# A change to a kernel

A Trainium2 kernel in raw Bass. Each change is traced through the code before it is run; then its result is given, and at the end why.

## The inputs

From the reference program:

~~~python
kernel_name = 'mk_vit_tower_d1_tok_img256_r4_ecae91'
~~~

The reference program's inputs, by name, type and shape:

~~~text
x: float32 [32, 64, 64, 1]
L0_tok_p_w: float32 [3, 32]
L0_tok_p_b: float32 [32]
L0_tok_fw1: float32 [4, 32, 32, 12, 12, 2]
L0_tok_fw2: float32 [4, 32, 32, 12, 12, 2]
L0_tok_w_w: float32 [4, 32, 32]
L0_tok_w_b: float32 [4, 32]
L0_tok_bn_g: float32 [4, 32]
L0_tok_bn_b: float32 [4, 32]
L0_tok_q_w: float32 [32, 1]
L0_tok_q_b: float32 [1]
L0_attn_W_qkv: float32 [192, 64]
L0_attn_b_qkv: float32 [192]
L0_attn_kln_w: float32 [16, 1, 4]
L0_attn_kln_b: float32 [16, 1, 4]
L0_attn_vln_w: float32 [16, 1, 4]
L0_attn_vln_b: float32 [16, 1, 4]
L0_attn_W_proj: float32 [64, 64]
L0_attn_b_proj: float32 [64]
L0_ffn_Wr: float32 [64, 64]
L0_ffn_br: float32 [64]
L0_ffn_W1: float32 [64, 64, 128]
L0_ffn_b1: float32 [64, 128]
L0_ffn_W2: float32 [64, 128, 64]
L0_ffn_b2: float32 [64, 64]
~~~

## The kernel

This version passes the check below. Parts that the changes do not touch are left out, as marked.

~~~python
import concourse.bass as bass
from concourse import mybir
from contextlib import ExitStack
import numpy as np
B, S, CH, LAYERS = 32, 64, 32, 4
QG, JN = 4, 8
KX, KY = 24, 12
KG = KX // QG
GM = KG * KY * 2
NPIX = S * S
CW = 512
NC = NPIX // CW
YF = KY * 2
XB = 4
EPS = 1e-5
# ... lines 16 to 21 left out
def constants():
# ... lines 23 to 64 left out
    mask = np.kron(np.eye(16), np.ones((4, 4))) / S
# ... lines 66 to 68 left out
    out = dict(tri=tri, pid=pid, fxs=fxs.reshape(128, 128), fyw=fyw.reshape(128, 64), txs=txs.reshape(128, 256), tyx=tyx.reshape(128, 128),
               ident=np.eye(128), avg=avg, grid=grid, mask=mask, iota=iota,
               f1=f1.reshape(128, 96), f2=f2.reshape(128, 24), gs=gs.reshape(12, GM), tyl=tyl.reshape(128, 128), txl=txl.reshape(128, 256))
    return {k: np.ascontiguousarray(v.astype(np.float32)) for k, v in out.items()}
def vit_tower(nc, x, lift_w, fw, w_w, scales, q_w, q_b, W_qkv, b_qkv, kln_w, kln_b, vln_w, vln_b,
              W_proj, b_proj, Wr, br, w_first, w_two, w_one, b2, c_tri, c_pid, c_fxs, c_fyw, c_txs, c_tyx, c_ident, c_avg, c_grid, c_mask, c_iota,
# ... lines 75 to 80 left out
    with ctx:
        def sb(name, shape, dt=fp32):
            return ctx.enter_context(nc.sbuf_tensor(name, shape, dt))
        def sem(name):
            return ctx.enter_context(nc.semaphore(name))
        big = sb("big", [128, JN, NPIX])
# ... lines 87 to 116 left out
        def tail(n, rows=128):
            pos[0] += n
            return flat[0:rows, pos[0] - n:pos[0]]
        TT = 16
        res = tail(1024)
        xn, xc, sq = tail(1024), tail(2048), tail(2048)
        red, red2, red3 = tail(512), tail(512), tail(512)
        kv = tail(2048)
        xt, rt = tail(2048, 65), tail(2048, 65)
        qt, kvm, ct = tail(2048, 64), tail(2048, 64), tail(2048, 64)
        gl, lg, comb = tail(1024), tail(1024), tail(1024)
        mx, ixf, gate = tail(128), tail(128), tail(64)
        acc = tail(1024)
        first, second, chosen = tail(1024), tail(1024), tail(512).bitcast(bf16)
        pos_ = xc[:, 0:1024]
        ntile, base = tail(64), tail(64)
# ... lines 133 to 138 stand in the diff
        yg = tail(1024).rearrange("p (s n) -> p s n", s=4)
        ysel = [gl, lg]
        assert pos[0] <= JN * NPIX
        wpos = [0]
# ... lines 143 to 149 stand in the diff
        w1_all = [pool_[:, 13312 + n * 128:13440 + n * 128] for n in range(EXPERTS // 2)]
        w2_all += [modes[:, 1024 + n * 65:1088 + n * 65] for n in range(SLOT_TILES - EXPERTS)]
        w1_all += [modes[:, 3104 + n * 128:3232 + n * 128] for n in range((SLOT_TILES - EXPERTS) // 2)]
        w12 = modes[:, 1024:3104].rearrange("p (n c) -> p n c", c=65)
        b1_first = modes[:, 5152:5216]
# ... lines 155 to 157 left out
        tri16 = tailw(64, 128).bitcast(bf16)
        wmean = tailw(32, 65)
# ... lines 160 to 182 left out
        PA, PB, PC, PD = [[p[:, 0:512], p[:, 512:1024]] for p in pairs]
# ... lines 184 to 192 left out
        v_free = sem("v_free")
# ... lines 194 to 211 left out
        tail_in, ones_set, tail_chain = sem("tail_in"), sem("ones_set"), sem("tail_chain")
        pixels_sent, res_in = [sem("pixels_sent0"), sem("pixels_sent1")], sem("res_in")
        xn_ready, xt_full, xt_ready = sem("xn_ready"), sem("xt_full"), sem("xt_ready")
        var_ready, std_ready, sq_ready = sem("var_ready"), sem("std_ready"), sem("sq_ready")
        kv_full, q_full, qt_ready, kv_taken, kv_ready = (sem("kv_full"), sem("q_full"), sem("qt_ready"),
# ... lines 217 to 223 stand in the diff
        texf_ready, texr_full, texp_ready, slot_ready = (sem("texf_ready"), sem("texr_full"), sem("texp_ready"),
                                                         sem("slot_ready"))
        scattered, scattered_rest = sem("scattered"), sem("scattered_rest")
        first_sent, wd_in = sem("first_sent"), [sem(f"wd_in{s}") for s in range((SLOT_TILES - EXPERTS) // 4)]
# ... lines 228 to 244 left out
        def _(sp):
# ... lines 246 to 253 left out
            sp.dma_start(liftr, lift_w[0:1, :].broadcast_to([24, CH])).then_inc(first_in, 16)
            sp.dma_start(ident[:, :], c_ident).then_inc(first_in, 16)
            sp.wait_ge(zeroed, 4)
            for g in range(QG):
                r = slice(g * CH, (g + 1) * CH)
# ... lines 259 to 265 left out
            def pixels(p, s):
# ... lines 267 to 273 left out
                for k in range(2):
                    for a in range(2):
                        for b in range(2):
                            c, r = s * 4 + k * 2 + b, (a * 2 + b) * 32
                            dst = pix[:, s, k * 512:(k + 1) * 512].rearrange("p (h n) -> p h n", h=2)
                            sp.dma_start(dst[r:r + 4], xv[2 * p + a, c]).then_inc(pix_in[s], 16)
                            if p == 0:
                                sp.dma_start(dst[r + 4:r + 7], gv[c]).then_inc(pix_in[s], 16)
            for i in range(4):
                load_weights(0, i)
            for q in range(QG):
                r = slice(q * CH, (q + 1) * CH)
# ... lines 286 to 291 left out
            for dst, src in ((fxs, c_fxs), (fyw, c_fyw), (txs, c_txs), (tyx, c_tyx), (avg, c_avg)):
                sp.dma_start(dst[:, :], src).then_inc(consts_in, 16)
            sp.dma_start(qb[:, :], q_b.rearrange("(a c) -> a c", a=1).broadcast_to([128, 1])).then_inc(consts_in, 16)
# ... lines 295 to 321 left out
            sp.dma_start(wlt, w_last).then_inc(low_in, 16)
            sp.dma_start(tyl, c_tyl).then_inc(low_in, 16)
            sp.wait_ge(v_full, 5)
            sp.dma_start(txl, c_txl).then_inc(low_in, 16)
# ... lines 326 to 332 stand in the diff
                sp.dma_start(lnwb[:, n * 64:(n + 1) * 64],
                             src.rearrange("h (a o) d -> a (h o d)", a=1).broadcast_to([128, 64])).then_inc(tail_in, 16)
            pv = pixels_out.rearrange("(q j) (h r n) -> r q j h n", q=QG, h=2, r=4)
            for j in range(JN):
                sp.wait_ge(b_free, B0 + LAYERS * BL - BF + j * 2 + 4)
                for r in range(4):
                    sp.dma_start(pv[r][:, j], proj[r * 32:r * 32 + QG, j, :, :]).then_inc(pixels_sent[j // 4], 16)
            for h in range(2):
                sp.wait_ge(pixels_sent[h], 256)
                for q in range(QG):
                    sp.dma_start(res[q * 32:(q + 1) * 32, h * 512:(h + 1) * 512].rearrange("p (j n) -> p j n", j=4),
                                 pixels_out[q * JN + h * 4:q * JN + h * 4 + 4].rearrange("j (xp n) -> xp j n", xp=32)).then_inc(res_in, 16)
            sp.wait_ge(low_full, 1)
            for n in range(4):
                sp.dma_start(pool_[:, 9216 + n * 2048:11264 + n * 2048], w_first[:, n * 2048:(n + 1) * 2048]).then_inc(first_sent, 16)
            sp.dma_start(b1_first, w_first[:, 8192:8256]).then_inc(first_sent, 16)
            def tokens(g):
                src = slots_x[g * 512:(g + 1) * 512, :].rearrange("(k p) n -> p k n", k=4)
                sp.dma_start(xg[:, g % XG, :].rearrange("p (k n) -> p k n", k=4), src).then_inc(xg_in[g % XG], 16)
# ... lines 352 to 355 left out
            def further(n):
                r, e = slice((n % 2) * 64, (n % 2 + 1) * 64), bass.ds(es[n], 1)
# ... lines 358 to 378 left out
        def _(pool):
# ... lines 380 to 391 left out
            pool.memset(big[:, 0, 0:nz], 0.0).then_inc(zeroed, 1)
            pool.wait_ge(zeroed, 5)
            for h in range(2):
                pool.dma_start(slots_x[h * SLOT_TILES * 64:(h + 1) * SLOT_TILES * 64, :].rearrange("(p r) n -> p (r n)", p=128),
# ... lines 396 to 402 stand in the diff
                pool.memset(dst, value).then_inc(ones_set, 1)
# ... lines 404 to 409 stand in the diff
                                            None).then_inc(scattered if k * TT + t < NMOST else scattered_rest, 16)
            for g in range(GROUPS):
                pool.wait_ge(yg_ready, g + 1)
                pool.dma_start(slots_y[g * 512:(g + 1) * 512, :].rearrange("(k p) n -> p k n", k=4),
# ... lines 414 to 417 left out
            for part, count in enumerate(PARTS):
                for _ in range(count):
                    for k in range(2):
                        pool.indirect_dma_start(ysel[k][:, t * 64:(t + 1) * 64], None, slots_y,
                                                bass.IndirectOffsetOnAxis(ap=slot[:, k * TT + t:k * TT + t + 1],
# ... lines 423 to 425 left out
        def _(act):
# ... lines 427 to 429 left out
            def forward(l):
                for n in range(JN * 4):
                    v = big[:, n // 4, (n % 4) * 1024:(n % 4 + 1) * 1024]
                    act.activation(v, v, ACT.Relu, bias=bn[:, 9:10], scale=bn[:, 8:9]).then_inc(v_ready, 1)
            def negate(l):
                for i in range(STEPS):
                    act.wait_ge(w_in[i % 4], (2 * l + 1 + i // 4 if i % 4 < 2 else l + 1) * 16)
                    w = wslot[i % 4].rearrange("p (m r o) -> p m r o", m=24, r=2)[:, :, 0, :]
                    act.activation(w, w, ACT.Copy, scale=bn[:, 14:15]).then_inc(w_ready, 1)
            def inverse(l):
                def u_out(p, c, a):
                    full, free, P = ((c_full, c_free, PC), (d_full, d_free, PD))[a]
                    act.wait_ge(full, C0 + l * CL + p * NC + c + 1)
                    dst = big[:, 2 * p + a, :].rearrange("p (h k n) -> p k h n", h=2, k=NC)[:, c]
                    act.activation(dst, P[c % 2].rearrange("p (h n) -> p h n", h=2), ACT.Identity,
# ... lines 445 to 460 left out
            def negate_last(i):
# ... lines 462 to 466 left out
                act.activation(w, w, ACT.Copy, scale=bn[:, 14:15]).then_inc(w_ready, 1)
            def mixed_out(k):
                y = vlow[k].rearrange("p (b n) -> p b n", n=32)
                for v in range(2):
                    o = (k % 3) * 1024 + v * 512
                    act.wait_ge(v_taken, 2 * k + v + 1)
                    act.activation(y[:, :, v * 12:v * 12 + 12], banks[:, o:o + 384].rearrange("p (x b) -> p b x", b=B),
                                   ACT.Copy).then_inc(v_copied, 1)
# ... lines 475 to 485 left out
            for j in range(0, JN):
                for h in range(2):
                    act.wait_ge(v_free, j * NC + h * 4 + 8)
                    act.activation(proj[:, j, h, :], PB[h][:, :], ACT.Identity, bias=qbias[:, 0:1]).then_inc(b_free, 1)
            def deviation(n, scale, bias):
                act.wait_ge(var_ready, n)
                act.activation(red3[:, 0:bias], red2[:, 0:bias], ACT.Sqrt, scale=scale).then_inc(std_ready, 1)
            def xt_out(n):
                for b in range(4):
                    act.wait_ge(xt_full, n * 4 + b + 1)
                    act.activation(xt[0:64, b * 512:(b + 1) * 512], (PB + PC)[b][0:64, :], ACT.Copy).then_inc(xt_ready, 1)
# ... lines 497 to 518 stand in the diff
                act.wait_ge(xg_turned, g + 1)
                if g > 1:
                    act.wait_ge(hid_full, g - 1)
                act.activation(xgt[:, g % 2, :], PA[g % 2][:, 0:256], ACT.Copy).then_inc(xgt_ready, 1)
            def units(g):
# ... lines 524 to 526 left out
                for k in (0, 2):
                    done = act.activation(hid[:, g % 2, k * 128:(k + 1) * 128], (PB, PD)[g % 2][0][:, k * 64:k * 64 + 128],
# ... lines 529 to 542 left out
        def _(dve):
            for s, n in ((a_free, 2), (b_free, 2), (c_free, 2), (d_free, 2), (v_free, 4)):
                dve.sem_inc(s, n)
            def forward(l):
                a0, b0 = A0 + l * AL, B0 + l * BL
                last = l == LAYERS - 2
                def turn(j, i):
# ... lines 550 to 555 left out
                def rows_out(j):
# ... lines 557 to 567 left out
                    dve.sem_inc(dx_ready, 1)
                def spectra_out(j):
# ... lines 570 to 572 left out
                    src = P[:, :].rearrange("p (h n) -> p h n", h=2)[:, :, 0:384].rearrange("p h (m c) -> p m h c", c=16)
                    dst = spec.rearrange("p k x (j q) -> p j q k x", q=QG)[:, j]
                    if not last:
                        dst = spec.rearrange("p k x (j g s i) -> p j s g i k x", g=2, s=2, i=2)[:, j // 2, j % 2]
                    dve.transpose(dst, src).then_inc(free, 1)
                for j in range(JN + 2):
                    for i in range(4 if j < JN else 0):
                        turn(j, i)
# ... lines 581 to 584 left out
            def mixing(l):
                dve.tensor_copy(cur[:, :], params[:, l, :]).then_inc(cur_ready, 1)
                for n, base in ((1, 1024), (0, 2560)):
                    dve.wait_ge(m_full, 2 * l + 1)
                    P = banks[:, base:base + 1536]
                    src = bass.AP(P.tensor, P.offset, [P.ap[0], [1, 64], [512, 2], [64, 16]])
                    dve.transpose(ysp[:, n].rearrange("p r c b -> p (r c) b"), src).then_inc(m_free, 1)
                dve.wait_ge(m_full, 2 * l + 2)
                for h in range(2):
                    for r in range(2):
                        P = banks[:, r * 32 + h * 16:r * 32 + h * 16 + 1024]
                        src = bass.AP(P.tensor, P.offset, [P.ap[0], [1, 16], [512, 2], [64, 16]])
                        dve.transpose(ysp[:, 2, r, h * 16:(h + 1) * 16, :], src).then_inc(m_free, 1)
            def inverse(l):
                def turn(p, h):
# ... lines 600 to 603 left out
                    P = banks[:, 2048:4096] if p == 0 and h == 0 else banks[:, 0:2048]
                    src = P.rearrange("p (g k n) -> p n k g", g=QG, k=8)
                    dst = zt[:, p % 2].rearrange("p x (q c) -> p c q x", q=QG)[:, h * 16:(h + 1) * 16]
                    dve.transpose(dst, src).then_inc(z_free, 1)
                def take(p, c, a):
                    dve.wait_ge((c_free, d_free)[a], C0 + l * CL + p * NC + c + 3)
                    src = big[:, 2 * p + a, :].rearrange("p (h k n) -> p k h n", h=2, k=NC)[:, c]
                    dve.bn_stats(stats[:, (2 * p + a) * NC + c, :], src).then_inc(stat_done, 1)
                turn(0, 0)
                turn(0, 1)
                for p in range(JN // 2):
                    for c in range(NC):
                        take(p, c, 0)
                        take(p, c, 1)
                        if c in (2, 5) and p < JN // 2 - 1:
                            turn(p + 1, c // 3)
            def norm(l):
                n = [0]
                def step(ins):
                    n[0] += 1
                    ins.then_inc(bn_chain, 1)
                    dve.wait_ge(bn_chain, l * 5 + n[0])
                dve.wait_ge(stat_done, (l + 1) * JN * NC)
                dve.sem_inc(dve_past, 1)
                dve.bn_aggr(bn[:, 0:2], stats[:, :, :]).then_inc(bn_mm, 1)
                dve.wait_ge(bn_mm, l * 4 + 2)
                step(dve.tensor_tensor(bn[:, 3:4], bn[:, 0:1], PD[0][:, 0:1], ALU.subtract))
# ... lines 631 to 633 left out
                dve.tensor_scalar(bn[:, 4:5], PD[1][:, 1:2], EPS, None, ALU.add).then_inc(bn_sq, 1)
                dve.wait_ge(bn_sq, 2 * l + 2)
                step(dve.reciprocal(bn[:, 6:7], bn[:, 5:6]))
                step(dve.tensor_tensor(bn[:, 8:9], bn[:, 6:7], cur[:, 129:130], ALU.mult))
                step(dve.scalar_tensor_tensor(bn[:, 9:10], bn[:, 2:3], bn[:, 8:9], cur[:, 130:131], ALU.mult, ALU.add))
                dve.sem_inc(bn_done, 1)
            dve.wait_ge(first_in, NFIRST)
            dve.tensor_tensor(lsel.rearrange("p (m c) -> p m c", m=24), liftr.unsqueeze(1).to_broadcast([24, 24, CH]),
                              ident[0:24, 0:24].unsqueeze(2).to_broadcast([24, 24, CH]), ALU.mult).then_inc(lsel_ready, 1)
            for n, (P, full, free, k) in enumerate(((PA, a_full, a_free, 0), (PA, a_full, a_free, 1),
                                                    (PB, b_full, b_free, 0), (PB, b_full, b_free, 1))):
                dve.wait_ge(full, k + 1)
                dst = xk.rearrange("p (f n a) -> p f n a", f=2 * KX, n=B // 2)[:, :, n * 4:(n + 1) * 4, :]
                dve.tensor_copy(dst, P[k][0:64, 0:384].rearrange("p (n f a) -> p f n a", n=4, f=2 * KX)).then_inc(free, 1)
            dve.wait_ge(d_full, 1)
            dve.tensor_copy(gsum, PD[0][:, 0:GM]).then_inc(d_free, 1)
            for h in range(2):
                dve.wait_ge(c_full, h + 1)
                dve.tensor_copy(xsp[:, h * 384:(h + 1) * 384], PC[h][0:24, 0:384]).then_inc(c_free, 1)
            dve.wait_ge(d_free, 3)
            for k in range(6):
                full, free, P = ((a_full, a_free, pairs[0]), (b_full, b_free, pairs[1]))[k % 2]
                dve.wait_ge(full, 2 + k // 2 + 1)
                src = P[:, :].rearrange("p (h n) -> p h n", h=2)[:, :, 0:384].rearrange("p h (x b) -> p h x b", b=B)
                g = gsum[:, k * KX:(k + 1) * KX].rearrange("p (h x) -> p h x", h=2).unsqueeze(3).to_broadcast([128, 2, 12, B])
                dve.tensor_tensor(spec[:, k, 0:KX, :].rearrange("p (h x) b -> p h x b", h=2), src, g, ALU.add).then_inc(free, 1)
# ... lines 660 to 662 left out
            dve.sem_inc(lmix_ready, 1)
# ... lines 664 to 686 left out
            for g in range(QG):
                r = slice(g * 32, (g + 1) * 32)
# ... lines 689 to 706 left out
            def line_sums():
                dve.wait_ge(v_copied, 2)
                then(dve.tensor_tensor(y0, vlow[0][0:64].rearrange("p (b n) -> p n b", n=32)[:, 0:KX, :], first_x, ALU.subtract))
# ... lines 710 to 717 left out
            def second_moment(dst, stat, tmp):
                then(dve.bn_aggr(spare[:, 368 + tmp:370 + tmp], stat))
                then(dve.scalar_tensor_tensor(col[dst], col[tmp], col[tmp], col[tmp + 1], ALU.mult, ALU.add))
# ... lines 721 to 723 left out
            dve.tensor_tensor(gw.rearrange("p (g o) -> p g o", g=QG), PD[1][0:32, 64:192].rearrange("p (g o) -> p g o", g=QG),
                              cur[0:32, 0:32].unsqueeze(1).to_broadcast([32, QG, 32]), ALU.mult).then_inc(t1_taken, 1)
# ... lines 726 to 738 left out
            then(dve.tensor_scalar(bn[:, 3:4], bn[:, 3:4], EPS, None, ALU.add))
# ... lines 740 to 742 left out
            then(dve.tensor_tensor(col[7], col[7], col[6], ALU.subtract))
# ... lines 744 to 756 left out
            then(dve.reciprocal(bn[:, 6:7], bn[:, 5:6]))
# ... lines 758 to 761 left out
            then(dve.tensor_tensor(bn[:, 9:10], cur[:, 130:131], bn[:, 7:8], ALU.subtract))
# ... lines 763 to 766 left out
            dve.tensor_copy(shift, bn[:, 9:10].to_broadcast([128, 128])).then_inc(q_prep, 1)
            dve.sem_inc(bn_done, 1)
# ... lines 769 to 772 left out
            dve.transpose(turned_p[:, 1024:1536], PC[0]).then_inc(p1_turned, 1)
            dve.wait_ge(p1_turned, 2)
            for r in range(2):
                src = turned_p.rearrange("p (k j m) -> p j m k", k=6, m=32)[:, :, r:r + 3:2]
                dve.tensor_copy(xlow[:, :, r, :].rearrange("p j (h k) -> p j h k", h=2), src).then_inc(p1_ready, 1)
# ... lines 778 to 781 left out
            def step(ins):
                n[0] += 1
                ins.then_inc(tail_chain, 1)
                dve.wait_ge(tail_chain, n[0])
            def spread(a, k):
# ... lines 787 to 797 stand in the diff
                step(dve.tensor_tensor(c, grouped(src, 64), spread(red[:, 0:TT], 64), ALU.subtract))
                step(dve.tensor_tensor(w, c, c, ALU.mult))
                step(dve.tensor_reduce(red2[:, 0:TT], w, mybir.AxisListType.X, ALU.add))
# ... lines 801 to 808 stand in the diff
            step(dve.tensor_scalar(wmean, wmean, 0.25, None, ALU.mult))
            step(dve.tensor_tensor(w4, w4, spread(wmean, 4), ALU.subtract))
            dve.wait_ge(res_in, 128)
            dve.wait_ge(low_full, 1)
# ... lines 813 to 856 stand in the diff
                for t in range(b * 8, b * 8 + 8):
                    top = dve.max_index(ixs[:, t * 8:t * 8 + 8], mx[:, t * 8:t * 8 + 8], lg[:, t * 64:t * 64 + 64])
                step(top)
            step(dve.tensor_copy(ixf, ixs[:, :]))
            m8, i8 = grouped(mx, 8), grouped(ixf, 8)
            it = iota.unsqueeze(1).to_broadcast([128, TT, 64])
            f3, s3, c3 = grouped(first, 64), grouped(second, 64), grouped(comb, 64)
            step(dve.tensor_tensor(f3, it, i8[:, :, 0:1].to_broadcast([128, TT, 64]), ALU.is_equal))
            step(dve.tensor_tensor(s3, it, i8[:, :, 1:2].to_broadcast([128, TT, 64]), ALU.is_equal))
            step(dve.tensor_tensor(chosen, first, second, ALU.add))
            dve.sem_inc(chosen_ready, 1)
            step(dve.tensor_tensor(gate[:, 0:16], m8[:, :, 1], m8[:, :, 0], ALU.subtract))
            dve.sem_inc(dif_ready, 1)
            step(dve.tensor_scalar(ixf, ixf, 128.0, None, ALU.mult))
            e8 = grouped(ixf, 8)
            dve.wait_ge(ones_set, 5)
            dve.wait_ge(tot_full, 1)
            step(dve.tensor_scalar(base, PC[0][:, 0:64], 1.0 / 128, -0.50390625, ALU.mult, ALU.add))
            step(dve.tensor_scalar(base, base, 12582912.0, None, ALU.add))
            step(dve.tensor_scalar(ntile, base, -12582912.0, 0.0, ALU.add, ALU.max))
            step(dve.tensor_copy(run[0][:, 64:128], ntile))
            for k in range(6):
                a, b = run[k % 2], run[(k + 1) % 2]
                step(dve.tensor_tensor(b[:, 64:128], a[:, 64:128], a[:, 64 - 2 ** k:128 - 2 ** k], ALU.add))
            ends = run[0][:, 64:128]
            step(dve.tensor_tensor(base, ends, ntile, ALU.subtract))
            step(dve.tensor_tensor(base, base, iota, ALU.subtract))
            step(dve.tensor_scalar(base, base, 128.0, float((EXPERTS - 1) * 128), ALU.mult, ALU.add))
            dve.wait_ge(pos_full, 1)
            step(dve.scalar_tensor_tensor(grouped(sq[:, 0:1024], 64), grouped(pairs[1], 64), 128.0,
                                          base.unsqueeze(1).to_broadcast([128, TT, 64]), ALU.is_ge, ALU.mult))
            step(dve.tensor_tensor(pos_, pairs[1], sq[:, 0:1024], ALU.add))
            for n_, hot in enumerate((first, second)):
                step(dve.tensor_tensor(sq[:, 0:1024], pos_, hot, ALU.mult))
                s_ = slice(n_ * TT, (n_ + 1) * TT)
                step(dve.tensor_reduce(slotf[:, s_], grouped(sq[:, 0:1024], 64), mybir.AxisListType.X, ALU.add))
                step(dve.tensor_tensor(slotf[:, s_], slotf[:, s_], e8[:, :, n_], ALU.add))
                dve.tensor_copy(slot[:, s_], slotf[:, s_]).then_inc(slot_ready, 1)
            step(dve.tensor_scalar(sq[:, 0:64], ends, pid[:, 0:1], None, ALU.is_le))
            step(dve.tensor_reduce(texf, sq[:, 0:64], mybir.AxisListType.X, ALU.add))
            step(dve.tensor_scalar(texf, texf, float(EXPERTS - 1), None, ALU.min))
            dve.sem_inc(texf_ready, 1)
# ... lines 899 to 902 left out
            step(dve.reciprocal(gate[:, 48:64], gate[:, 32:48]))
            step(dve.tensor_tensor(gate[:, 32:48], gate[:, 16:32], gate[:, 48:64], ALU.mult))
            step(dve.tensor_tensor(f3, f3, spread(gate[:, 48:64], 64), ALU.mult))
            step(dve.tensor_tensor(s3, s3, spread(gate[:, 32:48], 64), ALU.mult))
            step(dve.tensor_tensor(comb, first, second, ALU.add))
            dve.sem_inc(comb_ready, 1)
            def units(g):
# ... lines 910 to 912 left out
                for k in (1, 3):
                    done = dve.tensor_scalar(hid[:, g % 2, k * 128:(k + 1) * 128], (PB, PD)[g % 2][1][:, k * 64 - 64:k * 64 + 64],
                                             b1_all[4 * g + k], 0.0, ALU.add, ALU.max)
                done.then_inc(odd_ready, 1)
            def outputs(g):
# ... lines 918 to 920 left out
                dve.tensor_copy(yg[:, g % 4, :], PC[g % 2][:, 0:256]).then_inc(yg_ready, 1)
# ... lines 922 to 929 left out
            for b in range(4):
                dve.wait_ge(ct_full, b + 1)
                dve.tensor_copy(ct[:, b * 512:(b + 1) * 512], (PB + PC)[b][0:64, :]).then_inc(ct_ready, 1)
            for b in range(2):
                dve.wait_ge(bias_full, b + 1)
                s_ = slice(b * 512, (b + 1) * 512)
                step(dve.tensor_tensor(acc[:, s_], PD[b][:, :], res[:, s_], ALU.add))
            t = 0
            for part, count in enumerate(PARTS):
                s_, t0 = slice(t * 64, (t + count) * 64), t
                dve.wait_ge(gathered[part], count * 32)
                for k, g0 in ((0, 48), (1, 32)):
                    y = grouped(ysel[k][:, s_], 64)
                    step(dve.tensor_tensor(y, y, spread(gate[:, g0 + t0:g0 + t0 + count], 64), ALU.mult))
                    step(dve.tensor_tensor(acc[:, s_], acc[:, s_], ysel[k][:, s_], ALU.add))
                dve.sem_inc(sum_ready, 1)
                t += count
        @block.tensor
        def _(pe):
            pe.wait_ge(images_in, 5 * 16)
            for n in range(B // 2):
                P, full = ((PA, a_full), (PB, b_full))[n // 8]
# ... lines 952 to 958 left out
            for h in range(2):
                for a in range(2):
                    o = a * KX * B + h * 384
                    mm = pe.matmul(PC[h][0:24, 0:384], f2[:, a, :], xk[:, o:o + 384], start=(a == 0), stop=(a == 1))
# ... lines 963 to 965 left out
            for k in range(6):
                full, free, P = ((a_full, a_free, PA), (b_full, b_free, PB))[k % 2]
# ... lines 968 to 976 left out
            def forward(l):
                fa, fb, fc, fd = A0 + l * AL, B0 + l * BL, C0 + l * CL + CI, D0 + l * CL + CI
                single = l == LAYERS - 2
                def gram_of(j):
                    for i in range(4):
                        pe.wait_ge(vt_ready, (l * JN + j) * 4 + i + 1)
                        for k in range(16):
                            o, m = (i % 2) * 1024 + k * 64, slice((k % 2) * 64, (k % 2 + 1) * 64)
# ... lines 985 to 989 left out
                def rows(j):
# ... lines 991 to 993 left out
                    for h in range(2):
                        for g in range(4):
                            src = vt[:, (2 * j + g % 2) % 3, :].rearrange("p (x h c) -> p h x c", x=32, h=2)
                            for q in range(QG):
                                r, m = slice(q * 32, (q + 1) * 32), slice(g * 32, (g + 1) * 32)
                                c = slice((g // 2) * 16, (g // 2 + 1) * 16)
                                last = pe.matmul((PA + PB)[q][m, :], fyw[r, h * 32:(h + 1) * 32], src[r, h, :, c],
# ... lines 1001 to 1004 left out
                def columns(j):
                    full, free, P, base = ((c_full, c_free, PC, fc), (d_full, d_free, PD, fd))[0 if single else j % 2]
                    pe.wait_ge(dx_ready, l * JN + j + 1)
                    pe.wait_ge(free, base + (j if single else j // 2) + 2)
                    for r in range(2):
                        for k in range(2):
                            for c in range(2):
                                m = slice(c * 64, (c + 1) * 64)
                                src = dx[m, :, :, r * 16 + k * 6:r * 16 + k * 6 + 6].rearrange("p q c f -> p q f c")
                                last = pe.matmul(P[c][k * 64:(k + 1) * 64, 0:384], fxs[m, r * 64:(r + 1) * 64], src,
# ... lines 1015 to 1055 left out
            def inverse(l, first):
                base = C0 + l * CL
                def spread(p, h):
                    if p > 0:
                        pe.wait_ge(z_free, l * JN + 2 * p + h)
                    out_banks = PC + PD if p == 0 and h == 0 else PA + PB
                    for t in range(2):
                        for r in range(2):
                            for a in range(2):
                                for g in range(QG):
                                    m, j = slice(g * 32, (g + 1) * 32), 2 * p + a
                                    o = out_banks[g][a * 64:(a + 1) * 64, t * 192:(t + 1) * 192]
                                    last = pe.matmul(o, txs[m, r * 128 + t * 64:r * 128 + t * 64 + 64],
                                                     ysp[m, :, r, h * 16:(h + 1) * 16, j * 4:j * 4 + 4], start=(r == 0), stop=(r == 1))
                    last.then_inc(z_full, 1)
                def conv(p, c):
                    pe.wait_ge(c_free, base + p * NC + c + 1)
                    pe.wait_ge(d_free, base + p * NC + c + 1)
                    for s in range(2):
                        for g in range(2):
                            r, m = slice(g * 64, (g + 1) * 64), slice(s * 64, (s + 1) * 64)
                            src = big[r, 2 * p + s, :].rearrange("p (h k n) -> p k h n", h=2, k=NC)[:, c]
# ... lines 1078 to 1085 left out
                def rows(p, c):
                    pe.wait_ge(z_free, l * JN + 2 * p + 2)
                    for k in range(4):
                        for a in range(2):
                            full, P = ((c_full, PC), (d_full, PD))[a]
                            m = slice(a * 64, (a + 1) * 64)
# ... lines 1092 to 1099 left out
                spread(0, 0)
                pe.wait_ge(m_free, 6 * l + 6)
                spread(0, 1)
                pe.wait_ge(z_free, l * JN + 1)
                for p in range(JN // 2):
                    for c in range(NC):
# ... lines 1106 to 1110 left out
                        if c in (2, 5) and p < JN // 2 - 1:
                            spread(p + 1, c // 3)
# ... lines 1113 to 1136 left out
            def mixed(k):
# ... lines 1138 to 1143 left out
                for t in range(2):
                    if t == 1:
                        pe.wait_ge(m_turn, k + 1)
                    for x_ in range(12):
                        for h in range(2):
                            r, v = slice(h * 64, (h + 1) * 64), (t + h) % 2
# ... lines 1150 to 1184 left out
            for k in range(6):
                for q in range(QG):
                    s_ = spec[:, k].rearrange("p x (j q) -> p q j x", q=QG)[:, q]
                    last = pe.matmul(low_part(k, q), minus_p, s_, start=False, stop=(k % 2 == 1))
            last.then_inc(p1_full, 1)
            pe.matmul(PD[0][:, 402:403], shift, qcol[:, 0:1], start=True, stop=True).then_inc(q_prep, 1)
            for j in range(JN):
                for c in range(NC):
# ... lines 1193 to 1195 left out
                    pe.matmul(PB[c // 4][r:r + 32, :], qscaled[:, :], big[:, j, c * CW:(c + 1) * CW], start=True,
                              stop=True).then_inc(v_free, 1)
            pe.wait_ge(p1_ready, 2)
            for j in range(JN):
                for r in range(2):
                    for q in range(QG):
                        m, o = slice(q * 32, (q + 1) * 32), (4 + q) * 512 + (j // 4) * 128
# ... lines 1203 to 1207 left out
            for h in range(2):
                for x2 in range(2):
                    for t in range(2):
                        for q in range(QG):
                            for i in range(4):
                                r, o = slice(i * 32, i * 32 + KY), i * 512 + h * 128 + x2 * 64
# ... lines 1214 to 1218 left out
            def keep_busy(n, bank):
                for _ in range(n):
                    pe.matmul(bank[:, 256:512], marks_bf[:, 0:128], marks_bf[:, 0:256], start=True, stop=True)
            def tokens_to_columns(src, banks_, full):
                for t in range(TT):
                    last = pe.transpose(banks_[t // 4][0:64, (t % 4) * 128:(t % 4 + 1) * 128], src[:, t * 64:(t + 1) * 64],
# ... lines 1225 to 1237 stand in the diff
                    last.then_inc(kv_full, 1)
            for b in range(4):
# ... lines 1240 to 1248 stand in the diff
                for j in range(h * 4, h * 4 + 4):
                    for x2 in range(2):
                        for q in range(QG):
                            r, o = slice(q * 32, (q + 1) * 32), (j * 2 + x2) * 128
                            last = pe.matmul((PA + PB)[q][0:64, j * 64:(j + 1) * 64], kv[r, o:o + 64],
                                             kv[r, o + 64:o + 128], start=(x2 == 0), stop=(x2 == 1))
# ... lines 1255 to 1270 stand in the diff
                last = pe.matmul(PA[t // 8][:, (t % 8) * 64:(t % 8 + 1) * 64], rt[:, t * 128:(t + 1) * 128], wproj[:, :],
# ... lines 1272 to 1284 stand in the diff
            keep_busy(64, PD[1])
            pe.wait_ge(chosen_ready, 1)
            pe.wait_ge(ones_set, 5)
            for t in range(TT):
                last = pe.matmul(PC[0][:, 0:64], ones_m[:, :], chosen[:, t * 64:(t + 1) * 64], start=(t == 0), stop=(t == TT - 1))
            last.then_inc(tot_full, 1)
            for b in range(2):
                pe.matmul(PB[b][:, :], tri16[:, :], chosen[:, b * 512:(b + 1) * 512], start=True, stop=False)
            for s in range(TT - 1):
                for b in range(2):
                    lo = max(s + 1, 8 * b)
                    n = 8 * b + 8 - lo
                    if n > 0:
                        earlier = chosen[:, s * 64:(s + 1) * 64].unsqueeze(1).to_broadcast([128, n, 64])
                        last = pe.matmul(PB[b][:, (lo - 8 * b) * 64:512], ones_m[:, :], earlier, start=False, stop=(s == 8 * b + 6))
            last.then_inc(pos_full, 1)
            pe.wait_ge(texf_ready, 1)
            pe.matmul(PD[0][0:1, 0:128], texf[:, 0:1], ident[:, :], start=True, stop=True).then_inc(texr_full, 1)
            def turn(g):
                if g > 1:
                    pe.wait_ge(xgt_ready, g - 1)
                    keep_busy(2, PA[g % 2])
                pe.wait_ge(xg_in[g % XG], g // XG * 16 + 16)
                for k in range(2):
                    last = pe.transpose(PA[g % 2][:, k * 128:(k + 1) * 128], xg[:, g % XG, k * 128:(k + 1) * 128], ident[:, :])
                last.then_inc(xg_turned, 1)
            def hidden(g):
# ... lines 1312 to 1317 left out
                for k in range(4):
                    r, o = slice((k % 2) * 64, (k % 2 + 1) * 64), slice(k // 2 * 128, (k // 2 + 1) * 128)
                    last = pe.matmul((PB, PD)[g % 2][k % 2][:, o], w1_all[2 * g + k // 2][r, :], xgt[r, g % 2, o], start=True,
                                     stop=True)
                last.then_inc(hid_full, 1)
            def outputs(g):
# ... lines 1324 to 1327 left out
                for k in range(4):
                    last = pe.matmul(PC[g % 2][:, k * 64:(k + 1) * 64], hid[:, g % 2, k * 128:(k + 1) * 128], w2_all[4 * g + k],
# ... lines 1330 to 1333 left out
            keep_busy(44, PA[0])
            pe.wait_ge(scattered_rest, (32 - NMOST) * 16)
            keep_busy(12, PA[0])
            turn(0)
            turn(1)
            hidden(0)
            for g in range(GROUPS):
                if g + 2 < GROUPS:
                    turn(g + 2)
# ... lines 1343 to 1347 left out
            tokens_to_columns(comb, PB + PC, ct_full)
            pe.wait_ge(ct_ready, 4)
            for t in range(TT):
# ... lines 1351 to 1420 left out
~~~

## The check

Each version is built for the chip and then run in the instruction-level simulator with its race detector on. The run must end, and the outputs must be finite and agree with the reference within bounds. A version can fail by a data race, a semaphore race, a deadlock, NaN or inf, wrong values, a read of memory that it has not written, or a refusal by the build. The simulator fills memory that was never written with NaN and refuses most reads of bytes that still belong to an earlier tile.

## Change 1, to the kernel above

~~~diff
--- before.py
+++ after.py
@@ -133,6 +133,7 @@
         run = [tail(128), tail(128)]
         slotf, texf = tail(32), tail(1)
         ones_m = tail(64).bitcast(bf16)
+        brb, wrc, mean64 = tail(64), tail(64, 64), tail(64, 64)
         xg = modes[:, 5632:7680].rearrange("p (s n) -> p s n", s=XG)
         xgt = tail(512).rearrange("p (s n) -> p s n", s=2)
         hid = tail(1024).rearrange("p (s n) -> p s n", s=2)
@@ -143,7 +144,7 @@
         def tailw(n, rows):
             wpos[0] += n
             return modes[0:rows, wpos[0] - n:wpos[0]]
-        wqkv, wproj, wroute = tailw(192, 65), tailw(64, 65), tailw(64, 65)
+        wqkv, wproj, wroute = tailw(192, 65), tailw(64, 65), tailw(64, 64)
         b2all, mask, iota, lnwb = tailw(64, 64), tailw(64, 64), tailw(64, 128), tailw(256, 128)
         tri, pid = tailw(128, 128), tailw(1, 128)
         w2_all = [pool_[:, 9216 + n * 64:9280 + n * 64] for n in range(EXPERTS)]
@@ -217,7 +218,9 @@
                                                          sem("kv_taken"), sem("kv_ready"))
         kvm_full, kvm_ready, att_full, rt_ready = sem("kvm_full"), sem("kvm_ready"), sem("att_full"), sem("rt_ready")
         proj_full, gelu_ready, lg_full = sem("proj_full"), sem("gelu_ready"), sem("lg_full")
-        lg_ready, pos_full = sem("lg_ready"), sem("pos_full")
+        pos_full = sem("pos_full")
+        res_ready, rstd_ready, xn2_ready = sem("res_ready"), sem("rstd_ready"), sem("xn2_ready")
+        mean_full, centred = sem("mean_full"), sem("centred")
         dif_ready, exp_ready, comb_ready = sem("dif_ready"), sem("exp_ready"), sem("comb_ready")
         ct_full, ct_ready, bias_full = sem("ct_full"), sem("ct_ready"), sem("bias_full")
         slots_zeroed, chosen_ready, tot_full = sem("slots_zeroed"), sem("chosen_ready"), sem("tot_full")
@@ -326,7 +329,7 @@
             sp.wait_ge(bn_done, LAYERS)
             for dst, src in ((wqkv[0:64, :], W_qkv), (wqkv[64:65, :], b_qkv.rearrange("(a n) -> a n", a=1)),
                              (wproj[0:64, :], W_proj), (wproj[64:65, :], b_proj.rearrange("(a n) -> a n", a=1)),
-                             (wroute[0:64, :], Wr), (wroute[64:65, :], br.rearrange("(a n) -> a n", a=1)),
+                             (wroute[0:64, :], Wr), (brb, br.rearrange("(a n) -> a n", a=1).broadcast_to([128, 64])),
                              (b2all, b2), (mask, c_mask), (iota, c_iota), (tri, c_tri), (pid, c_pid)):
                 sp.dma_start(dst, src).then_inc(tail_in, 16)
             for n, src in enumerate((kln_w, vln_w, kln_b, vln_b)):
@@ -396,7 +399,7 @@
                                big[:, 0, 0:nz]).then_inc(slots_zeroed, 16)
             for h in range(2):
                 pool.wait_ge(pixels_sent[h], 256)
-            fills = ((xt[64:65, :], 1.0), (rt[64:65, :], 1.0), (ones_m[:, :], 1.0), (run[0][:, 0:64], 0.0), (run[1][:, 0:64], 0.0))
+            fills = ((xt[64:65, :], 1.0), (rt[64:65, :], 1.0), (ones_m[:, :], 1.0), (run[0][:, 0:64], 0.0), (run[1][:, 0:64], 0.0), (mean64, 1.0 / 64))
             for n, (dst, value) in enumerate(fills):
                 if n:
                     pool.wait_ge(ones_set, n)
@@ -404,6 +407,7 @@
             pool.wait_ge(slots_zeroed, 32)
             for k in range(2):
                 pool.wait_ge(slot_ready, k + 1)
+                pool.wait_ge(xn2_ready, TT)
                 for t in range(TT):
                     pool.indirect_dma_start(slots_x, bass.IndirectOffsetOnAxis(ap=slot[:, k * TT + t:k * TT + t + 1], axis=0),
                                             xn[:, t * 64:(t + 1) * 64],
@@ -497,22 +501,23 @@
             deviation(1, 1.0, TT)
             xt_out(0)
             for b in range(4):
-                act.wait_ge(kv_taken, b + 1)
-                act.activation(sq[:, b * 512:(b + 1) * 512], xc[:, b * 512:(b + 1) * 512], ACT.Square).then_inc(sq_ready, 1)
+                act.wait_ge(kv_full, b + 1)
+                act.activation(sq[:, b * 512:(b + 1) * 512], (PA + PB)[b][:, :], ACT.Square).then_inc(sq_ready, 1)
+            deviation(2, 1.0 / 3, 512)
             for b in range(4):
                 act.wait_ge(q_full, b + 1)
                 act.activation(qt[:, b * 512:(b + 1) * 512], (PC + PD)[b][0:64, :], ACT.Copy).then_inc(qt_ready, 1)
-            deviation(2, 1.0 / 3, 512)
             act.preload_act_table(ACT.Gelu)
             for b in range(2):
                 act.wait_ge(proj_full, b + 1)
                 act.activation(gl[:, b * 512:(b + 1) * 512], PA[b][:, :], ACT.Gelu).then_inc(gelu_ready, 1)
             act.preload_act_table(ACT.Sqrt)
+            xt_out(1)
             deviation(3, 1.0, TT)
-            xt_out(1)
-            for b in range(2):
-                act.wait_ge(lg_full, b + 1)
-                act.activation(lg[:, b * 512:(b + 1) * 512], PA[b][:, :], ACT.Copy).then_inc(lg_ready, 1)
+            act.wait_ge(rstd_ready, 1)
+            for t in range(TT):
+                act.activation(xn[:, t * 64:(t + 1) * 64], xc[:, t * 64:(t + 1) * 64], ACT.Copy,
+                               scale=red3[:, t:t + 1]).then_inc(xn2_ready, 1)
             act.wait_ge(dif_ready, 1)
             act.activation(gate[:, 16:32], gate[:, 0:16], ACT.Exp).then_inc(exp_ready, 1)
             def turned(g):
@@ -787,11 +792,7 @@
                 return a.unsqueeze(2).to_broadcast([a.shape[0], a.shape[1], k])
             def grouped(a, k):
                 return a.rearrange("p (g k) -> p g k", k=k)
-            def over_deviation(dst, groups, k):
-                step(dve.reciprocal(red3[:, 0:groups], red3[:, 0:groups]))
-                step(dve.tensor_tensor(grouped(dst, k), grouped(xc[:, 0:groups * k], k), spread(red3[:, 0:groups], k),
-                                       ALU.mult))
-            def normalise(src, dst, turn):
+            def moments(src, turn):
                 c, w = grouped(xc[:, 0:1024], 64), grouped(sq[:, 0:1024], 64)
                 step(dve.tensor_reduce(red[:, 0:TT], grouped(src, 64), mybir.AxisListType.X, ALU.add))
                 step(dve.tensor_scalar(red[:, 0:TT], red[:, 0:TT], 1.0 / 64, None, ALU.mult))
@@ -801,8 +802,10 @@
                 step(dve.tensor_scalar(red2[:, 0:TT], red2[:, 0:TT], 1.0 / 64, EPS, ALU.mult, ALU.add))
                 dve.sem_inc(var_ready, 1)
                 dve.wait_ge(std_ready, turn)
-                over_deviation(dst, TT, 64)
-            dve.wait_ge(tail_in, 15 * 16)
+                step(dve.reciprocal(red3[:, 0:TT], red3[:, 0:TT]))
+            dve.wait_ge(tail_in, 16 * 16)
+            dve.wait_ge(mean_full, 1)
+            dve.tensor_tensor(wrc, wroute[0:64, :], PD[0][0:64, 0:64], ALU.subtract).then_inc(centred, 1)
             step(dve.tensor_copy(tri16[:, :], tri[:, :]))
             w4 = grouped(wqkv[:, 64:192], 4)
             step(dve.tensor_reduce(wmean, w4, mybir.AxisListType.X, ALU.add))
@@ -813,44 +816,56 @@
             r4 = res.rearrange("p (h l n) -> p l h n", h=2, l=4)
             step(dve.tensor_tensor(r4, r4, banks[:, 0:2048].rearrange("p (l n) -> p l n", l=4)[:, :, 0:256]
                                    .rearrange("p l (h n) -> p l h n", h=2), ALU.add))
-            normalise(res, xn, 1)
+            moments(res, 1)
+            step(dve.tensor_tensor(grouped(xn, 64), grouped(xc[:, 0:1024], 64), spread(red3[:, 0:TT], 64), ALU.mult))
             dve.sem_inc(xn_ready, 1)
-            for b in range(4):
-                dve.wait_ge(kv_full, b + 1)
-                dve.tensor_copy(xc[:, b * 512:(b + 1) * 512], (PA + PB)[b][:, :]).then_inc(kv_taken, 1)
+            def weighted(b):
+                w_ = lnwb[:, 0:128].unsqueeze(1).to_broadcast([128, 4, 128])
+                dve.tensor_tensor(grouped(xc[:, b * 512:(b + 1) * 512], 128), grouped((PA + PB)[b][:, :], 128), w_,
+                                  ALU.mult).then_inc(kv_taken, 1)
             for b in range(4):
                 dve.wait_ge(sq_ready, b + 1)
+                if b > 0:
+                    weighted(b - 1)
                 step(dve.tensor_reduce(red2[:, b * 128:(b + 1) * 128], grouped(sq[:, b * 512:(b + 1) * 512], 4),
                                        mybir.AxisListType.X, ALU.add))
             dve.sem_inc(var_ready, 1)
+            weighted(3)
+            dve.wait_ge(kv_taken, 4)
             dve.wait_ge(std_ready, 2)
-            step(dve.tensor_scalar(red3[:, 0:512], red3[:, 0:512], EPS, None, ALU.add))
             kv3 = kv.rearrange("p (t n) -> p t n", t=TT)
             for h in range(2):
                 s_, r = slice(h * 1024, (h + 1) * 1024), red3[:, h * 256:(h + 1) * 256]
+                step(dve.tensor_scalar(r, r, EPS, None, ALU.add))
                 step(dve.reciprocal(r, r))
                 step(dve.tensor_tensor(grouped(kv[:, s_], 4), grouped(xc[:, s_], 4), spread(r, 4), ALU.mult))
-                for n0_, op in ((0, ALU.mult), (1, ALU.add)):
-                    wb = lnwb[:, n0_ * 128:(n0_ + 1) * 128].unsqueeze(1).to_broadcast([128, TT // 2, 128])
-                    half = kv3[:, h * TT // 2:(h + 1) * TT // 2]
-                    step(dve.tensor_tensor(half, half, wb, op))
+                b_ = lnwb[:, 128:256].unsqueeze(1).to_broadcast([128, TT // 2, 128])
+                half = kv3[:, h * TT // 2:(h + 1) * TT // 2]
+                step(dve.tensor_tensor(half, half, b_, ALU.add))
                 dve.sem_inc(kv_ready, 1)
             for q in range(QG):
                 dve.wait_ge(kvm_full, q + 1)
-                step(dve.tensor_tensor(grouped(kvm[:, q * 512:(q + 1) * 512], 64), grouped((PA + PB)[q][0:64, :], 64),
-                                       mask.unsqueeze(1).to_broadcast([64, JN, 64]), ALU.mult))
-            dve.sem_inc(kvm_ready, 1)
+                dve.tensor_tensor(grouped(kvm[:, q * 512:(q + 1) * 512], 64), grouped((PA + PB)[q][0:64, :], 64),
+                                  mask.unsqueeze(1).to_broadcast([64, JN, 64]), ALU.mult).then_inc(kvm_ready, 1)
             for b in range(4):
                 dve.wait_ge(att_full, b + 1)
                 dve.tensor_tensor(rt[0:64, b * 512:(b + 1) * 512], (PC + PD)[b][0:64, :], xt[0:64, b * 512:(b + 1) * 512],
                                   ALU.add).then_inc(rt_ready, 1)
             step(dve.tensor_tensor(res, res, xn, ALU.add))
-            dve.wait_ge(gelu_ready, 2)
-            step(dve.tensor_tensor(res, res, gl, ALU.add))
-            normalise(res, xn, 3)
-            dve.sem_inc(xn_ready, 1)
             for b in range(2):
-                dve.wait_ge(lg_ready, b + 1)
+                dve.wait_ge(gelu_ready, b + 1)
+                s_ = slice(b * 512, (b + 1) * 512)
+                dve.tensor_tensor(res[:, s_], res[:, s_], gl[:, s_], ALU.add).then_inc(res_ready, 1)
+            dve.wait_ge(res_ready, 2)
+            moments(res, 3)
+            dve.sem_inc(rstd_ready, 1)
+            for b in range(2):
+                dve.wait_ge(lg_full, b + 1)
+                s_ = slice(b * 512, (b + 1) * 512)
+                step(dve.tensor_tensor(grouped(lg[:, s_], 64), grouped(PA[b][:, :], 64), spread(red3[:, b * 8:b * 8 + 8], 64),
+                                       ALU.mult))
+                step(dve.tensor_tensor(grouped(lg[:, s_], 64), grouped(lg[:, s_], 64),
+                                       brb.unsqueeze(1).to_broadcast([128, 8, 64]), ALU.add))
                 for t in range(b * 8, b * 8 + 8):
                     top = dve.max(mx[:, t * 8:t * 8 + 8], lg[:, t * 64:t * 64 + 64])
                 step(top)
@@ -1225,13 +1240,15 @@
                                         ident[:, :])
                     if t % 4 == 3:
                         last.then_inc(full, 1)
-            keep_busy(48, PD[1])
+            pe.wait_ge(tail_in, 16 * 16)
+            pe.wait_ge(ones_set, 6)
+            pe.matmul(PD[0][0:64, 0:64], mean64, wroute[0:64, :], start=True, stop=True).then_inc(mean_full, 1)
+            keep_busy(84, PD[1])
             pe.wait_ge(xn_ready, 1)
             tokens_to_columns(xn, PB + PC, xt_full)
-            pe.wait_ge(tail_in, 15 * 16)
-            pe.wait_ge(ones_set, 2)
-            pe.wait_ge(xt_ready, 4)
             for t in range(TT):
+                if t % 4 == 0:
+                    pe.wait_ge(xt_ready, (t // 4) + 1 if t < 8 else 4)
                 last = pe.matmul((PA + PB)[t // 4][:, (t % 4) * 128:(t % 4 + 1) * 128], xt[:, t * 128:(t + 1) * 128],
                                  wqkv[:, 64:192], start=True, stop=True)
                 if t % 4 == 3:
@@ -1240,9 +1257,7 @@
                 pe.matmul((PC + PD)[b][0:64, :], wqkv[:, 0:64], xt[:, b * 512:(b + 1) * 512], start=True,
                           stop=True).then_inc(q_full, 1)
             pe.wait_ge(kv_taken, 1)
-            keep_busy(24, PA[0])
-            pe.wait_ge(sq_ready, 4)
-            keep_busy(40, PA[0])
+            keep_busy(64, PA[0])
             pe.wait_ge(kv_taken, 4)
             for h in range(2):
                 pe.wait_ge(kv_ready, h + 1)
@@ -1255,16 +1270,15 @@
                             if j == JN - 1 and x2 == 1:
                                 last.then_inc(kvm_full, 1)
             pe.wait_ge(qt_ready, 4)
-            keep_busy(16, PD[1])
-            pe.wait_ge(kvm_ready, 1)
-            for j in range(JN):
-                for q in range(QG):
+            for q in range(QG):
+                pe.wait_ge(kvm_ready, q + 1)
+                for j in range(JN):
                     qv = qt[:, j * 256:(j + 1) * 256].rearrange("p (x n) -> p x n", x=2)[:, :, q * 32:(q + 1) * 32]
                     o = (PC + PD)[j // 2][0:64, (j % 2) * 256:(j % 2 + 1) * 256]
                     last = pe.matmul(o.rearrange("p (x n) -> p x n", x=2)[:, :, q * 32:(q + 1) * 32],
                                      kvm[:, q * 512 + j * 64:q * 512 + (j + 1) * 64], qv, start=True, stop=True)
-                if j % 2 == 1:
-                    last.then_inc(att_full, 1)
+                    if q == QG - 1 and j % 2 == 1:
+                        last.then_inc(att_full, 1)
             for t in range(TT):
                 if t % 4 == 0:
                     pe.wait_ge(rt_ready, t // 4 + 1)
@@ -1272,13 +1286,13 @@
                                  start=True, stop=True)
                 if t % 8 == 7:
                     last.then_inc(proj_full, 1)
-            pe.wait_ge(gelu_ready, 2)
-            keep_busy(60, PD[1])
-            pe.wait_ge(xn_ready, 2)
-            tokens_to_columns(xn, PB + PC, xt_full)
-            pe.wait_ge(xt_ready, 8)
+            pe.wait_ge(res_ready, 2)
+            tokens_to_columns(res, PB + PC, xt_full)
+            pe.wait_ge(centred, 1)
             for t in range(TT):
-                last = pe.matmul(PA[t // 8][:, (t % 8) * 64:(t % 8 + 1) * 64], xt[:, t * 128:(t + 1) * 128], wroute[:, :],
+                if t % 4 == 0:
+                    pe.wait_ge(xt_ready, 4 + t // 4 + 1)
+                last = pe.matmul(PA[t // 8][:, (t % 8) * 64:(t % 8 + 1) * 64], xt[0:64, t * 128:(t + 1) * 128], wrc,
                                  start=True, stop=True)
                 if t % 8 == 7:
                     last.then_inc(lg_full, 1)
~~~

### Trace

1. The hunks, in diff order:
 - Allocation: `brb`, `wrc`, `mean64` come from `tail`, and `wroute` shrinks to 64 rows.
 - Semaphores: `lg_ready` goes; `res_ready`, `rstd_ready`, `xn2_ready`, `mean_full` and `centred` come in.
 - SP: the DMA of `br` goes to `brb` instead of `wroute[64:65]`.
 - Pool: a sixth fill, `mean64`, and a wait on `xn2_ready`.
 - ACT: squares read PSUM, `deviation(2)` comes before the `qt` copies, `xt_out(1)` before `deviation(3)`, and 16 scaled copies write `xn`.
 - DVE: `moments`, `wrc`, `weighted`, per-q `kvm_ready`, split GELU adds, and logits scaled from PSUM.
 - PE: mean matmul, finer `xt_ready` waits, q-outer attention, and a router fed by unnormalised `res` and `wrc`.

2. Space. Printed tails before the new line: 6144 (`res`, `xn`, `xc`, `sq`), +1536 = 7680, +2048 = 9728, +4096 = 13824, +6144 = 19968, +3072 = 23040, +320 = 23360, +1024 = 24384, +2560 = 26944, +128 = 27072, +256 + 33 + 64 = 27425. The new 192 give 27617. Then `xgt`, `hid` and `yg` give 30177, against `JN * NPIX` = 32768. The growth is 192 columns. The assert should hold unless the hidden start of `pos` is large.

3. Who may touch the bytes of `brb`? The names `flat` and `pos` are set up in omitted lines, but `assert pos[0] <= JN * NPIX` bounds the tail by the per-partition size of `big` (`[128, JN, NPIX]`). That identifies the tail as an overlay of `big`. If `pos` starts at 0, `brb` is columns 27425 to 27488. 27425 - 6*4096 = 2849, so it lies in `big[:, 6, 2849:2913]`, chunk c = 5 (2560 to 3071) of j = 6. Another start only moves it to another chunk of `big`.

4. When is `brb` written? SP does `sp.wait_ge(bn_done, LAYERS)` and at once issues the list, with `(brb, br...broadcast_to([128, 64]))` sixth. No wait on `b_free` or `pixels_sent` comes before it. The other destinations in the list come from `tailw`, inside `modes`. The previous bias row was `wroute[64:65]`, also in `modes`, so the early load did not touch `big`.

5. Is `big` still read then? DVE's last preparation ends `dve.tensor_copy(shift, ...).then_inc(q_prep, 1)` and `dve.sem_inc(bn_done, 1)`. PE later runs, for j in 0..7 and c in 0..7, `pe.matmul(PB[c // 4][r:r + 32, :], qscaled[:, :], big[:, j, c * CW:(c + 1) * CW], ...)`. These 64 projection matmuls follow a `q_prep` matmul that reads `shift`, so they come after the last preparation. Trips: j=0, c=0 reads columns 0 to 511 of `big`; j=6, c=5 reads 27136 to 27647, which holds the 64 columns of `brb`; j=7, c=7 ends at 32767. All 64 reads together cover all of `big`.

6. Does a line order the DMA with those reads? SP waits for projections only afterwards: `sp.wait_ge(b_free, B0 + LAYERS * BL - BF + j * 2 + 4)` and then `pixels_sent`. On the other side, the first printed PE wait on `tail_in` is after the projection. Neither direction has an edge. The other tail users confirm the hazard: Pool runs `pool.wait_ge(pixels_sent[h], 256)` for both h before its fills, and SP waits `pixels_sent` before writing `res`. `mean64` is among those fills, so it is covered; `brb` is not. The DMA can overwrite activations before j=6 is projected.

7. Count of `tail_in`. New list: `wqkv` 2, `wproj` 2, `wroute` 1, `brb` 1, then `b2all`, `mask`, `iota`, `tri`, `pid` 5, making 11; the `lnwb` loop adds 4, so 15 DMAs and 240. Both `dve.wait_ge(tail_in, 16 * 16)` and the PE wait want 256. The diff swaps one DMA for another and adds none. The old waits of `15 * 16` matched exactly. From the printed lines PE and DVE therefore stop here for ever, a second fault. It comes later: PE reaches it only after the projection and low-mode matmuls.

8. K/V section. Does `weighted(b)` collide with ACT's Square in one bank? Iteration b waits `sq_ready` b+1 and then reads bank b-1, while ACT may read bank b+1. `weighted(3)` follows `sq_ready` 4. Different banks, so closed. `kv_taken` reaches 4 before `xc` is read, and `kv_ready` still follows it. The first weighting uses `lnwb[:, 0:128]`, both weights; 128:256 are the biases. The order is sound.

9. `xt_ready` waits: t=0 wants 1, t=4 wants 2, t=8 and t=12 want 4. PA is not read by `xt_out`, and PB is written only after all four copies. In the router both outputs are in PA, and `5..8` guard the columns.

10. Does the ACT queue deadlock by `deviation(2)` preceding `qt`? DVE posts `var_ready` from squares alone, so no. `xt_out(1)` needs `res_ready` 2, posted before `moments(res, 3)`. `deviation(3)` then finds `var_ready` 3. ACT writes `xn` after `rstd_ready`, later than DVE's `res + xn`.

11. Router values: centring `wroute` by its column mean stands for subtracting the token mean. The scale `red3` and then `brb` complete it, and `wrc` is 64 rows against `xt[0:64]`. Pool waits `xn2_ready` 16 before scattering. These hold.

12. Weighing: the unordered write of `brb` against the projection reads of `big` is reached during the projection. The missing sixteenth `tail_in` increment is certain too, but it stops the engines afterwards. A detector that checks accesses as they execute should name the race first; if it reports only after a completed run, the hang would show instead. The race depends on the overlay inferred in step 3. The forecast is a data race, with deadlock as the close alternative.

Verdict before the run: it fails with a data race (chance of passing: 3 in 100).

### Result

The version failed with a data race.

~~~text
RaceCondition: Single-core race (core 0)
READ(big) without proper synchronization with prior op WRITE(big) that updates tail_in to 96, but this READ only waited on tail_in >= 0. The prior op is SDMA packets on HWDGE queue of SP (qSPDynamicHW) engines 0,1,2,3,4,5,6,7,8,9,10,11,12,13,14,15 (#151 on engine 0).
Prior Instruction I-239 :  SP DMACopy out=[dt.float32@big_set+27425:[[32768, 128], [1, 64]]] in=[dt.float32@in_L0_ffn_br_set:[[0, 128], [1, 64]]] queue=qSPDynamicHW mode=Copy oob_is_err=True cce_op=AluOpType.bypass single_packet=False ant_dge_precooked=True  update:S[tail_in]+=16
Current Instruction I-9028 :  PE Matmult out=[dt.float32@banks_set+132608:[[4096, 32], [1, 512]]] in=[dt.float32@big_set+27136:[[32768, 128], [1, 512]], dt.float32@qscaled_set:[[32, 128], [1, 32]]] start_tensor_calc=True stop_tensor_calc=True tile_size=(128, 32) tile_position=(0, 32)  update:S[v_free]++1
~~~

## Trying a fix

Steps 3 to 6 found it: I-239, the sixth `tail_in` DMA (96), writes `brb` at `big` column 27425 unordered with projection read I-9028 from 27136. It can follow `pixels_sent`, like `res`. Step 7's waits for 256 against fifteen DMAs, 240, need mending too.

~~~diff
--- before.py
+++ after.py
@@ -330,5 +330,5 @@
             for dst, src in ((wqkv[0:64, :], W_qkv), (wqkv[64:65, :], b_qkv.rearrange("(a n) -> a n", a=1)),
                              (wproj[0:64, :], W_proj), (wproj[64:65, :], b_proj.rearrange("(a n) -> a n", a=1)),
-                             (wroute[0:64, :], Wr), (brb, br.rearrange("(a n) -> a n", a=1).broadcast_to([128, 64])),
+                             (wroute[0:64, :], Wr),
                              (b2all, b2), (mask, c_mask), (iota, c_iota), (tri, c_tri), (pid, c_pid)):
                 sp.dma_start(dst, src).then_inc(tail_in, 16)
@@ -346,4 +346,5 @@
                     sp.dma_start(res[q * 32:(q + 1) * 32, h * 512:(h + 1) * 512].rearrange("p (j n) -> p j n", j=4),
                                  pixels_out[q * JN + h * 4:q * JN + h * 4 + 4].rearrange("j (xp n) -> xp j n", xp=32)).then_inc(res_in, 16)
+            sp.dma_start(brb, br.rearrange("(a n) -> a n", a=1).broadcast_to([128, 64])).then_inc(tail_in, 16)
             sp.wait_ge(low_full, 1)
             for n in range(4):
@@ -804,5 +805,5 @@
                 dve.wait_ge(std_ready, turn)
                 step(dve.reciprocal(red3[:, 0:TT], red3[:, 0:TT]))
-            dve.wait_ge(tail_in, 16 * 16)
+            dve.wait_ge(tail_in, 15 * 16)
             dve.wait_ge(mean_full, 1)
             dve.tensor_tensor(wrc, wroute[0:64, :], PD[0][0:64, 0:64], ALU.subtract).then_inc(centred, 1)
@@ -1241,5 +1242,5 @@
                     if t % 4 == 3:
                         last.then_inc(full, 1)
-            pe.wait_ge(tail_in, 16 * 16)
+            pe.wait_ge(tail_in, 15 * 16)
             pe.wait_ge(ones_set, 6)
             pe.matmul(PD[0][0:64, 0:64], mean64, wroute[0:64, :], start=True, stop=True).then_inc(mean_full, 1)
~~~

Both `pixels_sent` waits end only after every projection result was copied and sent, so all 64 reads of `big` are over before `brb` is written. The count stays ten plus four plus one, 240, and PE and DVE wait for all of it. No wait cycle arises, because SP needs nothing from the tail there. The remaining risk is a hidden increment of `tail_in` or an unseen later reader of those columns; a pass is likely. Chance of passing: 84 in 100.

The patched version failed with a data race.

~~~text
RaceCondition: Single-core race (core 0)
WRITE(big) without proper synchronization with prior op READ(big) which is Activation instruction #366, but this WRITE is only synchronized with Activation instructions through #365.
Prior Instruction I-1916 : ACT Activation wait:S[rstd_ready]>=1 out=[dt.float32@big_set+1024:[[32768, 128], [1, 64]]] in=[dt.float32@big_set+2048:[[32768, 128], [1, 64]], 0, dt.float32@big_set+7168:[[32768, 128], [1, 1]], 0] func=ActivationFunctionType.Copy  update:S[xn2_ready]++1
Current Instruction I-3502 : DVE TensorTensor wait:S[tail_chain]>=61 out=[dt.float32@big_set+2048:[[32768, 128], [1, 1024]]] in=[dt.float32@banks_set+1024:[[4096, 128], [1, 1024]], dt.float32@big_set+4096:[[32768, 128], [1, 1024]]] op=AluOpType.add  update:S[tail_chain]++1
~~~

### A second try, on top of the first

The run no longer shows the `brb` race, and DVE has passed the mended `tail_in` wait; another fault, hidden before, now shows. I-1916 is ACT's first scaled copy (t=0) from `xc`, column 2048 of `big`, into `xn` at 1024. I-3502 is DVE's write of `pos_`, which is `xc[:, 0:1024]`, the same columns 2048 to 3071. Change 1 moved the normalisation's last reads of `xc` from DVE's `normalise` to ACT's 16 copies. After `rstd_ready`, DVE computes the logits, top choices and positions without any wait on those copies; only Pool waits for `xn2_ready`. DVE needs `xn2_ready` at `TT`, 16, before it writes `pos_`. Placing it there, rather than earlier, leaves the logits independent of the copies. No other printed DVE line after `rstd_ready` writes `xc` or `red3`, their two inputs.

~~~diff
--- before.py
+++ after.py
@@ -902,4 +902,5 @@
             step(dve.scalar_tensor_tensor(grouped(sq[:, 0:1024], 64), grouped(pairs[1], 64), 128.0,
                                           base.unsqueeze(1).to_broadcast([128, TT, 64]), ALU.is_ge, ALU.mult))
+            dve.wait_ge(xn2_ready, TT)
             step(dve.tensor_tensor(pos_, pairs[1], sq[:, 0:1024], ALU.add))
             for n_, hot in enumerate((first, second)):
~~~

All 16 copies increment `xn2_ready` once each, so DVE's wait for 16 ends after the last read of `xc`. ACT issues them straight after `rstd_ready`, which DVE posted earlier, and before its own wait on `dif_ready`, so no cycle forms. Pool's equal wait is unaffected and no space changes. The remaining risk is a later conflict in the gather, expert or combine stages, partly in omitted lines; those stages are little changed. Chance of passing: 88 in 100.

The patched version passed the check.

The run confirms that the three mends together pass the check; the patched version was not run on a chip. The change of the two `tail_in` waits from 256 to 240 was never run alone. The patch cures both races. PE's mean matmul and DVE's first tail step wait for `brb` through the `tail_in` count, as change 1 meant them to, and its load is now issued after both `pixels_sent` waits. DVE first reads `brb` for the logits, so a semaphore of its own, waited on there, would be enough for it.

## Why change 1 failed

The rule comes from the messages and the code: a write over live bytes, by an engine or by a DMA that it issues, must be ordered after their last reader by semaphores, directly or through other waits, when that reader is an instruction of another engine. Before the change, the bias row went to `wroute[64:65]` in `modes`, away from the overlay.

The second fault has the same rule under an alias: a buffer may be overwritten only after its last reader on another engine. Before the change, DVE did both, and `step` kept the order.

A chip can be harmed by the early load too: the Trainium skill's page "DMA: Bandwidth & Descriptors" says that DMA engines do not wait on semaphores and that any wait happens on the issuing sequencer before dispatch. SP has no wait there for PE's reads, so the bias can replace activations before PE reads them (not run).

The trace in hindsight. The forecast was right. Steps 3 to 6 decided it: overlay, early issue, j=6 c=5, no edge. Steps 2 and 3 left the tail's start open, since those lines are not printed; the message's 27425 settles it at 0. Step 7's hang recounts correctly, but no run showed it, because the first try mended both waits together with the load.

One hazard was missed and showed in the second run: the write of `pos_` over `xc`, which ACT's scaled copies may still read. Steps 10 and 11 looked only at `xn`. The patched version orders it.

To carry over. When a load is redirected into a buffer that overlays a live one, compute its columns and find the semaphore edge from the last reader of those columns to the DMA's issue. When a read moves from one engine to another, check also every alias that later overwrites its source, and recount the DMAs behind each wait.
